# A change to a kernel

A Trainium2 kernel in raw Bass. Each change is traced through the code before it is run; then its result is given, and at the end why.

## The inputs

From the reference program:

~~~python
kernel_name = 'mk_adaln_ffn_d1_seqx_r4_c95fc1'
~~~

The reference program's inputs, by name, type and shape:

~~~text
x: float32 [32, 64, 1024]
itok_B_8_3872: int32 [32]
L0_cond_log_dt: float32 [64]
L0_cond_C: float32 [64, 64, 2]
L0_cond_log_A_real: float32 [64, 64]
L0_cond_A_imag: float32 [64, 64]
L0_cond_D: float32 [64]
L0_ffn_gate_qweight: int32 [128, 2752]
L0_ffn_gate_scales: float16 [8, 2752]
L0_ffn_gate_zeros: int32 [8, 344]
L0_ffn_up_qweight: int32 [128, 2752]
L0_ffn_up_scales: float16 [8, 2752]
L0_ffn_up_zeros: int32 [8, 344]
L0_ffn_down_qweight: int32 [344, 1024]
L0_ffn_down_scales: float16 [22, 1024]
L0_ffn_down_zeros: int32 [22, 128]
~~~

## The kernel

This version passes the check below. Parts that the changes do not touch are left out, as marked.

~~~python
from contextlib import ExitStack
import numpy as np
import concourse.bass as bass
from concourse import mybir
F32 = mybir.dt.float32
F32R = mybir.dt.float32r
F16 = mybir.dt.float16
BF16 = mybir.dt.bfloat16
I32 = mybir.dt.int32
U16 = mybir.dt.uint16
ALU = mybir.AluOpType
ACT = mybir.ActivationFunctionType
P = 128
B, H, L = 32, 64, 1024
NS = 64
HID, INTER, PACK, GROUP = 1024, 2752, 8, 128
KT = L // P
# ... lines 18 to 30 stand in the diff
TAIL = NT - 1
M_TAIL = INTER - TAIL * P
TILES = 2 * NT
NH = HID // P
ROWS = G * NT
LAG = 11
QRING = 4
# ... lines 38 to 40 left out
TWO_PI = 2 * np.pi
PI1 = 6.28125
PI2 = float(np.float32(int((TWO_PI - PI1) * 2 ** 21) / 2 ** 21))
PI3 = float(np.float32(TWO_PI - PI1 - PI2))
LN2 = float(np.log(2))
LN2_1 = 0.693359375
LN2_2 = float(np.float32(LN2 - LN2_1))
PI_BELOW = float(np.nextafter(np.float32(np.pi), np.float32(0)))
C_B, C_A, C_LCOL = 0, 32, 64
C_OFFR, C_OFFR_T, C_OFFL, C_OFFL_T, C_NHPI = 72, 73, 74, 75, 76
# ... lines 51 to 59 stand in the diff
    t[:, C_OFFL] = np.where(real, np.pi / 2, np.pi)
    t[:, C_OFFL_T] = np.where(real, 0.25, 0.5)
# ... lines 62 to 68 stand in the diff
    def inc(self, ins):
        ins.then_inc(self.sem, 1)
        self.n += 1
    def value(self):
        return self.n
def is_tail(tau):
    return tau % NT == TAIL
# ... lines 76 to 79 left out
def down_at(tau, hid):
    n = NH * tau + hid
    return n + turns_before(n)
# ... lines 83 to 86 left out
def load_at(m, tau):
    if m in ("g", "u"):
        return "gu".index(m) if tau == 0 else 2 * tau + full_before(tau) - 1 + "gu".index(m)
    ahead = 0 if tau + 1 == TILES else 1 if is_tail(tau + 1) else 2
    return 2 * tau + full_before(tau + 1) + 1 + ahead
# ... lines 92 to 97 stand in the diff
            return ctx.enter_context(nc.sbuf_tensor(name, shape, dt))
        def sem(name):
            return ctx.enter_context(nc.semaphore(name))
        pair = [ctx.enter_context(nc.psum_tensor(f"pair{i}", [P, 2, 512], F32)) for i in range(4)]
        bank = [pair[i // 2][:, i % 2, :] for i in range(8)]
# ... lines 103 to 116 stand in the diff
            k_sb = sbo("k_sb", [32, HC, 32])
            par = sbo("par", [P, 4, H])
            zero = sbo("zero", [H, P])
            ident = sbo("ident", [P, P])
            with ExitStack() as early:
                def sbe(name, shape, dt=F32):
                    return early.enter_context(nc.sbuf_tensor(name, shape, dt))
                logs = sbe("logs", [H, 1 + NS])
                exps = sbe("exps", [H, 1 + NS])
                power = sbe("power", [H, 1 + NS])
                power_i = sbe("power_i", [H, 1 + NS], I32)
                rest = sbe("rest", [H, 1 + NS])
                c_in = sbe("c_in", [H, NS, 2])
                ai_in = sbe("ai_in", [H, NS])
                dt, eA = exps[:, 0:1], exps[:, 1:1 + NS]
                (are, are_arg, aim, exp_are, half_aim, arg_s, arg_c, sn, cs, em1, t1, t2, t3, zr, zi, inv) = (
                    sbe(n, [H, NS]) for n in ("are", "are_arg", "aim", "exp_are", "half_aim", "arg_s", "arg_c", "sn",
                                              "cs", "em1", "t1", "t2", "t3", "zr", "zi", "inv"))
            y_nat = sbo("y_nat", [P, 2, KT, P])
            tab = sbo("tab", [P, C_N])
# ... lines 137 to 143 stand in the diff
            s_rows = sbo("s_rows", [P, 3, 2, P], F16)
            s_full = sbo("s_full", [P, 3, 2, P])
            s_none = sbo("s_none", [P, 2, 2, P])
            s_inv = s_none[:].rearrange("p m a n -> p (m a n)")[:, 0:2 * ROWS].rearrange("p (m r) -> p m r", m=2)
            z_rows = sbo("z_rows", [P, 3, 2, P // PACK], I32)
            z_one = sbo("z_one", [P, 3, 2, P], BF16)
        with ExitStack() as half_2:
            y2 = half_2.enter_context(nc.sbuf_tensor("y2", [P, KT, HALF], F32))
        o16 = sb("o16", [P, NH, HALF], F16)
        x_fin = sb("x_fin", [P, 4, HID])
        acc = sb("acc", [P, NH, HALF])
        sil = sb("sil", [P, 2, 512])
        mid_h = sb("mid_h", [P, 2, HALF], F32R)
        mid_l = sb("mid_l", [P, 2, HALF], F32R)
        w = {m: [None, sb(f"w{m}1", [P, G, P], F32R)] for m in ("g", "u")}
        w["d"] = [sb("wd0", [P, HID], F32R), None]
        q_in = [sb(f"q_in{i}", [P, G, P], I32) for i in range(2)]
        w["g"][0], w["u"][0] = sb("wg0", [P, G, P], F32R), sb("wu0", [P, G, P], F32R)
        z_in = [sb(f"z_in{i}", [P, G, P], BF16) for i in range(2)]
        q_in += [sb(f"q_in{i}", [P, G, P], I32) for i in range(2, QRING)]
        z_in += [sb(f"z_in{i}", [P, G, P], BF16) for i in range(2, QRING)]
        w["d"][1] = sb("wd1", [P, HID], F32R)
        ai_loaded, c_loaded, d_loaded = sem("ai_loaded"), sem("c_loaded"), sem("d_loaded")
        tab_in, ident_in_sb, lens_in = sem("tab_in"), sem("ident_in_sb"), sem("lens_in")
        x_loaded = [sem(f"x_loaded{i}") for i in range(NG)]
        logs_in, u_all_ready = sem("logs_in"), sem("u_all_ready")
        t_loaded = [sem(f"t_loaded{i}") for i in range(TRING)]
        k_stored, zero_stored, const_ready = sem("k_stored"), sem("zero_stored"), sem("const_ready")
        dve_step = sem("dve_step")
# ... lines 173 to 185 stand in the diff
        q_loaded = [sem(f"q_loaded{i}") for i in range(QRING)]
        q_shifted, centered = sem("q_shifted"), sem("centered")
        gate_mm, gate_scaled, up_mm, up_scaled = sem("gate_mm"), sem("gate_scaled"), sem("up_mm"), sem("up_scaled")
        mid_done, midh_done, midl_done = sem("mid_done"), sem("midh_done"), sem("midl_done")
        down_mm, down_taken = sem("down_mm"), sem("down_taken")
        x2_cast, x2_split = sem("x2_cast"), sem("x2_split")
        o16_done = [sem("o16_done0"), sem("o16_done1")]
        x_fin_in = [sem(f"x_fin_in{i}") for i in range(8)]
        out_ready, out_stored = sem("out_ready"), [sem(f"out_stored{i}") for i in range(4)]
        gate_ps, down_ps, up_ps = pair[0], [pair[1], pair[2]], pair[3]
        def x_rows(g):
            return bass.AP(x.tensor, g * (HG * L), [[H * L, B], [L, HG], [1, L]])
        def x_in(g):
            return u_all[:, g].rearrange("p c r -> p (c r)")
        def x_slot(hf, tt):
            if hf == 1 and tt >= 4:
                return q_in[tt - 4][:].rearrange("p g n -> p (g n)").bitcast(F32)
# ... lines 203 to 205 left out
        def _(sp):
            sp.dma_start(logs[:, 0:1], log_dt.rearrange("(h o) -> h o", o=1)).then_inc(logs_in, 16)
            sp.dma_start(logs[:, 1:1 + NS], log_A).then_inc(logs_in, 16)
            sp.dma_start(ai_in[:], A_imag).then_inc(ai_loaded, 16)
            sp.dma_start(tab[:], ctab).then_inc(tab_in, 16)
            sp.dma_start(x_in(0), x_rows(0)).then_inc(x_loaded[0], 16)
            sp.dma_start(ident[:], ident_in).then_inc(ident_in_sb, 16)
# ... lines 213 to 219 stand in the diff
            sp.wait_ge(zero_stored, 16)
# ... lines 221 to 227 stand in the diff
                for hh in range(HG):
# ... lines 229 to 235 stand in the diff
                for m, s in ((0, gs), (1, us)):
                    sp.dma_start(s_rows[:, m, 0, :],
                                 bass.AP(s.tensor, 0, [[P, 16], [INTER, G], [1, P]])).then_inc(rows_in, 16)
                    sp.dma_start(s_rows[0:5 * G, m, 1, :],
                                 bass.AP(s.tensor, 16 * P, [[P, 5], [INTER, G], [1, P]])).then_inc(rows_in, 16)
                    sp.dma_start(s_rows[5 * G:6 * G, 0, 1, M_TAIL * m:M_TAIL * m + M_TAIL],
                                 bass.AP(s.tensor, TAIL * P, [[INTER, G], [1, M_TAIL]])).then_inc(rows_in, 16)
                sp.dma_start(s_rows[:, 2, 0, :], bass.AP(ds.tensor, 0, [[P, P], [1, P]])).then_inc(rows_in, 16)
                sp.dma_start(s_rows[0:ROWS - P, 2, 1, :],
                             bass.AP(ds.tensor, P * P, [[P, ROWS - P], [1, P]])).then_inc(rows_in, 16)
                zw, row = P // PACK, INTER // PACK
                for m, z in ((0, gz), (1, uz)):
                    sp.dma_start(z_rows[:, m, 0, :],
                                 bass.AP(z.tensor, 0, [[zw, 16], [row, G], [1, zw]])).then_inc(rows_in, 16)
                    sp.dma_start(z_rows[0:5 * G, m, 1, :],
                                 bass.AP(z.tensor, 16 * zw, [[zw, 5], [row, G], [1, zw]])).then_inc(rows_in, 16)
                    sp.dma_start(z_rows[5 * G:6 * G, 0, 1, zw // 2 * m:zw // 2 * m + zw // 2],
                                 bass.AP(z.tensor, TAIL * zw, [[row, G], [1, zw // 2]])).then_inc(rows_in, 16)
                sp.dma_start(z_rows[:, 2, 0, :], bass.AP(dz.tensor, 0, [[zw, P], [1, zw]])).then_inc(rows_in, 16)
                sp.dma_start(z_rows[0:ROWS - P, 2, 1, :],
                             bass.AP(dz.tensor, P * zw, [[zw, ROWS - P], [1, zw]])).then_inc(rows_in, 16)
            sp.dma_start(shifts[:], stab).then_inc(shifts_in, 16)
# ... lines 258 to 314 stand in the diff
                if tau + 1 < TILES:
                    load_weights("g", tau + 1)
                    if not is_tail(tau + 1):
                        load_weights("u", tau + 1)
                load_weights("d", tau)
                if tau == NT + 1:
                    sp.wait_ge(x2_split, KT)
# ... lines 322 to 337 left out
            sp.wait_ge(centered, loads)
# ... lines 339 to 343 left out
                else:
                    sp.wait_ge(down_taken, turn_at(1, tt // 2) + 1)
                store_out(1, tt)
            for tt in range(4):
# ... lines 348 to 358 stand in the diff
                pool.tensor_tensor(xs[:, 1, :, here], y_nat[:, g % 2], xs[:, 0, :, here].bitcast(F32), ALU.subtract
                                   ).then_inc(x1_split, 1)
            def split_mid(tau):
                n = M_TAIL if is_tail(tau) else P
                pool.wait_ge(mid_done, tau + 1)
                if tau >= 2:
                    pool.wait_ge(down_mm, down_at(tau - 2, NH - 1) + 1)
# ... lines 366 to 373 stand in the diff
                                   ).then_inc(x2_split, 1)
            def cast_out(hid):
                pool.wait_ge(x2_split, KT)
                pool.wait_ge(down_taken, down_at(TAIL, hid) + 1)
                pool.tensor_copy(o16[:, hid, :], acc[:, hid, :]).then_inc(o16_done[0], 1)
            for tau in range(TILES):
                if tau == TAIL:
# ... lines 381 to 383 left out
                if tau == TAIL:
# ... lines 385 to 392 left out
        def _(act):
            act.wait_ge(ident_in_sb, 16)
            act.copy(ident16[:], ident[:]).then_inc(ident16_ready, 1)
# ... lines 396 to 403 left out
            def functions_right(c):
                n = CHUNKS[c][1]
                act.wait_ge(f_args, c * 5 + 4)
                act.activation(e_r[:, 0:n], e_r[:, 0:n], ACT.Exp).then_inc(f_done, 1)
                act.wait_ge(f_args, c * 5 + 5)
                act.activation(e_l[:, 0:n], e_l[:, 0:n], ACT.Exp).then_inc(f_done, 1)
                act.wait_ge(f_args, c * 5 + 6)
                act.activation(s_r[:, 0:n], s_r[:, 0:n], ACT.Sin).then_inc(f_done, 1)
            def functions_left(c):
                n = CHUNKS[c][1]
                act.wait_ge(f_args, c * 5 + 7)
# ... lines 415 to 457 stand in the diff
                        functions_right(c)
                    if c < NCH and g % 4 == 1:
                        functions_left(c)
                    if g < HALF_G:
                        act.wait_ge(y_ready, 2 * g + 2)
                        act.copy(xs[:, 0, :, P * g:P * g + P], y_nat[:, g % 2]).then_inc(x1_cast, 1)
            def scale_gate(tau, g):
                hf, t = divmod(tau, NT)
                for tb in range(2):
                    act.wait_ge(gate_mm, 2 * (G * tau + g) + tb + 1)
                    act.activation(gate_ps[:, tb, :], gate_ps[:, tb, :], ACT.Copy,
                                   scale=ratio[:, 0, G * t + g:G * t + g + 1]).then_inc(gate_scaled, 1)
            def take_gate(tau):
                hf, t = divmod(tau, NT)
                if tau:
                    act.wait_ge(midl_done, tau)
                n, to = (M_TAIL, P - M_TAIL) if t == TAIL else (P, 0)
                for tb in range(2):
                    act.wait_ge(gate_mm, 2 * (G * tau + G - 1) + tb + 1)
                    act.activation(sil[to:to + n, tb, :], gate_ps[0:n, tb, :], ACT.Silu,
                                   scale=ratio[0:n, 0, G * t + G - 1:G * t + G]).then_inc(gate_scaled, 1)
            def scale_up(tau, g):
                hf, t = divmod(tau, NT)
                for tb in range(2):
                    act.wait_ge(up_mm, 2 * (G * full_before(tau) + g) + tb + 1)
                    act.activation(up_ps[:, tb, :], up_ps[:, tb, :], ACT.Copy,
                                   scale=ratio[:, 1, G * t + g:G * t + g + 1]).then_inc(up_scaled, 1)
            for tau in range(TILES):
                for g in range(G):
# ... lines 487 to 490 left out
                    if tau == TAIL:
                        act.copy(xs[:, 0, g, :], y2[:, g, :]).then_inc(x2_cast, 1)
                    if g < G - 1 and not is_tail(tau):
                        scale_up(tau, g)
            for hid in range(NH):
                act.wait_ge(down_taken, down_at(TILES - 1, hid) + 1)
                act.copy(o16[:, hid, :], acc[:, hid, :]).then_inc(o16_done[1], 1)
        @block.vector
        def _(dve):
# ... lines 500 to 575 left out
            def wide(v, c):
                h0, n = CHUNKS[c]
# ... lines 578 to 580 left out
            def arguments(c):
                n = CHUNKS[c][1]
                if c:
                    dve.wait_ge(lr_ready, c)
                    dve.wait_ge(k_mm, c)
                dve.tensor_tensor(e_r[:, 0:n], wide(0, c), exponents(C_B, c), ALU.mult).then_inc(f_args, 1)
                dve.tensor_tensor(e_l[:, 0:n], wide(0, c), exponents(C_A, c), ALU.mult).then_inc(f_args, 1)
                dve.tensor_tensor(th_r[:, 0:n], wide(1, c), exponents(C_B, c), ALU.mult)
                do(dve.tensor_tensor(th_l[:, 0:n], wide(1, c), exponents(C_A, c), ALU.mult))
# ... lines 590 to 596 left out
            def reduce_right(c):
                n = CHUNKS[c][1]
                reduce(s_r[:, 0:n], th_r[:, 0:n], turns[:, 0:n], C_OFFR, C_OFFR_T)
                dve.tensor_scalar(s_r[:, 0:n], s_r[:, 0:n], -PI_BELOW, None, ALU.max).then_inc(f_args, 1)
            def reduce_left(c):
                n = CHUNKS[c][1]
                a, b = p_1[:, 0:n], p_2[:, 0:n]
                reduce(a, th_l[:, 0:n], turns[:, 0:n], C_OFFL, C_OFFL_T)
                do(dve.tensor_scalar(a, a, -PI_BELOW, None, ALU.max))
                do(dve.scalar_tensor_tensor(out=b, in0=a, scalar=-1.0, in1=a, op0=ALU.mult, op1=ALU.max))
                dve.sem_inc(f_args, 2)
            def combine(c):
                n = CHUNKS[c][1]
                a, b = p_1[:, 0:n], p_2[:, 0:n]
                dve.wait_ge(f_done, c * 5 + 8)
                dve.tensor_tensor(right[:, 0:n], e_r[:, 0:n], s_r[:, 0:n], ALU.mult)
                do(dve.tensor_tensor(a, a, wide(2, c), ALU.mult))
                do(dve.tensor_tensor(b, b, wide(3, c), ALU.mult))
                do(dve.tensor_tensor(a, a, b, ALU.subtract))
                dve.tensor_tensor(left[:, 0:n], a, e_l[:, 0:n], ALU.mult).then_inc(lr_ready, 1)
            def take_kernel(c):
                h0, n = CHUNKS[c]
                dve.wait_ge(k_mm, c + 1)
# ... lines 620 to 627 stand in the diff
                for k in range(2):
                    here = 0 if g < HALF_G else P * (g - HALF_G)
                    rows = y_nat[:, g % 2] if g < HALF_G else y2[:]
                    dve.wait_ge(conv_mm, g * HG + 2 * k + 2)
                    dve.tensor_tensor(
                        rows[:, :, here:here + P].rearrange("p c (b h) -> p h c b", h=HG)[:, 2 * k:2 * k + 2],
                        conv_ps[g % 2][k].rearrange("p (h c b) -> p h c b", h=2, c=KT),
                        bass.AP(mask_t[:].tensor, 0, [[KT * B, P], [0, 2], [B, KT], [1, B]]),
                        ALU.mult).then_inc(y_ready, 1)
            def unpack_rows():
                dve.wait_ge(rows_in, 16 * 16)
                words = z_rows[:].bitcast(U16).rearrange("p m a w -> p (m a w)")
                raw = z_one[:].bitcast(U16).rearrange("p m a n -> p (m a n)")
                for a in range(4):
                    ins = dve.tensor_scalar(raw.rearrange("p (w a) -> p w a", a=4)[:, :, a], words, 4 * a, 15,
                                            ALU.logical_shift_right, ALU.bitwise_and)
                do(ins)
                dve.tensor_scalar(z_one[:].rearrange("p m a n -> p (m a n)"), raw, 1.0, None, ALU.add
                                  ).then_inc(z_ready, 1)
                do(dve.tensor_scalar(s_none[:], s_rows[:, 0:2], 0.0, TINY, ALU.is_equal, ALU.mult))
                dve.tensor_copy(s_full[:, 2], s_rows[:, 2]).then_inc(s_ready, 1)
                dve.tensor_tensor(s_full[:, 0:2], s_rows[:, 0:2], s_none[:], ALU.add).then_inc(s_ready, 1)
            def take_scales():
                dve.wait_ge(s_turned, 1)
                do(dve.tensor_copy(s_turn[:, 0:2], s_ps[0].rearrange("p (m r) -> p m r", m=2)[:, :, 0:ROWS]))
                do(dve.tensor_copy(s_turn[:, 2], s_ps[1][:, 0:ROWS]))
                do(dve.reciprocal(s_inv, s_turn[:, 0:2]))
                by_group = [v.rearrange("p m (t g) -> p (m t) g", g=G) for v in (ratio[:], s_turn[:, 0:2], s_inv)]
                do(dve.tensor_tensor(by_group[0][:, :, 0:G - 1], by_group[1][:, :, 0:G - 1], by_group[2][:, :, 1:G],
                                     ALU.mult),
# ... lines 658 to 680 stand in the diff
                    dve.wait_ge(up_mm, 2 * G * full_before(tau - 1))
# ... lines 682 to 689 stand in the diff
            def multiply(tau):
                hf, t = divmod(tau, NT)
                dve.wait_ge(gate_scaled, 2 * G * (tau + 1))
                if t == TAIL:
                    n0 = P - M_TAIL
                    dve.scalar_tensor_tensor(out=sil[0:M_TAIL], in0=gate_ps[n0:P],
# ... lines 696 to 701 left out
            def take_down(tau, hid):
                hf, t = divmod(tau, NT)
                at = down_at(tau, hid)
                ps = down_ps[at % 2][:].rearrange("p a b -> p (a b)")
                scale = s_down[:, NH * t + hid:NH * t + hid + 1]
                dve.wait_ge(down_mm, at + 1)
                if t == 0:
                    if hf == 1:
                        dve.wait_ge(o16_done[0], hid + 1)
                    dve.tensor_scalar(acc[:, hid, :], ps, scale, None, ALU.mult).then_inc(down_taken, 1)
                else:
                    dve.wait_ge(down_taken, down_at(tau - 1, hid) + 1)
                    dve.scalar_tensor_tensor(out=acc[:, hid, :], in0=ps, scalar=scale, in1=acc[:, hid, :],
                                             op0=ALU.mult, op1=ALU.add).then_inc(down_taken, 1)
            def finish(hf, j):
                at = turn_at(hf, j)
                dve.wait_ge(down_mm, at + 1)
                for i in range(2):
                    tt = 2 * j + i
                    dve.wait_ge(x_fin_in[tt if hf else tt % 4], 48 if hf and tt < 4 else 16 if hf else 16 * (tt // 4 + 1))
                    to = x_slot(hf, tt)
                    dve.tensor_tensor(to, down_ps[at % 2][:, i, :].bitcast(F16), to, ALU.add
                                      ).then_inc(out_ready if i == 0 else down_taken, 1)
            dve.wait_ge(tab_in, 16)
            arguments(0)
            reduce_right(0)
            reduce_left(0)
            combine(0)
            dve.wait_ge(lens_in, 16)
            do(dve.tensor_copy(lens[:], lens_i[:]))
# ... lines 732 to 767 stand in the diff
                        multiply(tau - 1)
                    n = G * tau + g - LAG
                    if n >= 0:
# ... lines 771 to 773 left out
                    if tau + 1 < TILES:
                        if g == 1:
                            shift("g", tau + 1)
# ... lines 777 to 783 left out
                    if g == 5:
                        shift("d", tau)
                    if g == 6:
                        center("d", tau)
# ... lines 788 to 790 left out
            for j in range(4):
                finish(1, j)
        @block.tensor
# ... lines 794 to 814 stand in the diff
                if c:
                    pe.wait_ge(k_sb_ready, c)
                for h in range(CHUNKS[c][1]):
                    mm = pe.matmul(k_ps[0:32, 32 * h:32 * h + 32], left[:, h, :], right[:, h, :],
                                   start=True, stop=True)
                mm.then_inc(k_mm, 1)
# ... lines 821 to 840 stand in the diff
            def turn_scales():
                pe.wait_ge(s_ready, 2)
                for m in range(3):
                    to = s_ps[m // 2][:, 256 * (m % 2):256 * (m % 2) + ROWS]
                    pe.transpose(to[:, 0:P], s_full[:, m, 0, :], ident[:])
# ... lines 846 to 861 stand in the diff
                if g == 0:
                    pe.wait_ge(centered, load_at("g", tau) + 1)
                    if tau == 0:
                        pe.wait_ge(x1_split, HALF_G)
                    if tau and is_tail(tau - 1):
# ... lines 867 to 869 left out
                for tb in range(2):
                    if G * tau + g:
                        pe.wait_ge(gate_scaled, 2 * (G * tau + g) - 1 + tb)
                    for part in range(2):
                        mm = pe.matmul(gate_ps[:, tb, :], w["g"][tau % 2][:, g, :],
                                       xs[:, part, g, 512 * tb:512 * tb + 512],
                                       start=g == 0 and part == 0, stop=part == 1, skip_group_check=g > 0)
                    mm.then_inc(gate_mm, 1)
            def up(tau, g):
# ... lines 879 to 882 left out
                for tb in range(2):
                    if g:
                        pe.wait_ge(up_scaled, 2 * ((G - 1) * full_before(tau) + g) - 1 + tb)
                    for part in range(2):
                        mm = pe.matmul(up_ps[:, tb, :], w["u"][tau % 2][:, g, :],
                                       xs[:, part, g, 512 * tb:512 * tb + 512],
# ... lines 889 to 904 stand in the diff
                if j == 0:
                    pe.wait_ge(o16_done[hf], NH)
                    pe.wait_ge(ident16_ready, 1)
                pe.wait_ge(down_taken, at - 1)
                for i in range(2):
                    to = down_ps[at % 2][:, i, :].bitcast(F16)
                    for hid in range(NH):
                        mm = pe.transpose(to[:, P * hid:P * hid + P],
                                          o16[:, hid, P * (2 * j + i):P * (2 * j + i) + P], ident16[:])
                mm.then_inc(down_mm, 1)
            pe.wait_ge(y_ready, 2 * NG)
# ... lines 916 to 940 left out
        args.append(nc.dram_tensor(name, a.shape, mybir.dt.from_np(a.dtype), kind="ExternalInput").ap())
# ... lines 942 to 950 left out
~~~

## The check

Each version is built for the chip and then run in the instruction-level simulator with its race detector on. The run must end, and the outputs must be finite and agree with the reference within bounds. A version can fail by a data race, a semaphore race, a deadlock, NaN or inf, wrong values, a read of memory that it has not written, or a refusal by the build. The simulator fills memory that was never written with NaN and refuses most reads of bytes that still belong to an earlier tile. The race detector takes semaphore waits and drains, with what follows from them, as order. Queue order serves between TensorE's matmuls and transposes, except in the row-tile case below; on another engine it does not order a compute instruction's write after an earlier compute instruction's read, whatever the distance. It also counts as data races, when nothing orders them, two engines on one PSUM bank and 32-partition quadrant, reads included; two matmuls from different row tiles of one tiling mode into one bank and quadrant; and two Pool instructions in which different Q7 cores both read or both write the same 16 partitions, the cores being counted from each operand's start partition. A wait on an engine's compute instruction covers its earlier compute instructions. Most reads of SBUF or PSUM bytes last written under another tensor's name are refused, padding included.

## Change 1, to the kernel above

~~~diff
--- before.py
+++ after.py
@@ -18,13 +18,13 @@
 HG = 4
 NG = H // HG
 HC = 16
-CHUNKS = ((0, 4), (4, 4), (8, 8), (16, 16), (32, 16), (48, 16))
+CHUNKS = ((0, 8), (8, 8), (16, 16), (32, 16), (48, 16))
 NCH = len(CHUNKS)
-AHEAD = 3
+AHEAD = 2
 TOK = B * H
 HALF = TOK // 2
 HALF_G = NG // 2
-KPAD = P + L
+KPAD = L + P
 TRING = 8
 G = 8
 NT = 22
@@ -51,9 +51,9 @@
 C_N = 80
 def const_table():
     t = np.zeros((P, C_N), np.float32)
-    t[:, C_B:C_B + 32] = np.arange(32)
-    t[:, C_A:C_A + 32] = 32 * np.arange(32)
-    t[:, C_LCOL:C_LCOL + KT] = P * np.arange(KT)[None, :] + np.arange(P)[:, None]
+    t[:, C_B:C_B + 32] = np.arange(32)[::-1]
+    t[:, C_A:C_A + 32] = 32 * np.arange(32)[::-1]
+    t[:, C_LCOL:C_LCOL + KT] = P * np.arange(KT)[None, :] + np.arange(P)[::-1, None]
     real = np.arange(P) < NS
     t[:, C_OFFR] = np.where(real, np.pi / 2, 0)
     t[:, C_OFFR_T] = np.where(real, 0.25, 0)
@@ -62,7 +62,8 @@
     t[:, C_NHPI] = -np.pi / 2
     return t
 def shift_table():
-    return (4 * (np.arange(P) % PACK)).astype(np.int32)[:, None]
+    p = np.arange(P)
+    return (4 * np.stack([(P - 1 - p) % PACK, p % PACK], 1)).astype(np.int32)
 class Count:
     def __init__(self, sem):
         self.sem, self.n = sem, 0
@@ -92,6 +93,7 @@
 def build_program(nc, x, itok, log_dt, C, log_A, A_imag, D, gq, gs, gz, uq, us, uz, dq, ds, dz,
                   ctab, stab, ident_in, out):
     kpad = nc.dram_tensor("kernel_padded", (H, KPAD), F32, kind="Internal").ap()
+    rows_back = nc.dram_tensor("rows_backwards", (2, HID // PACK, INTER), I32, kind="Internal").ap()
     zscr = nc.dram_tensor("zeros_plus_one", (3, ROWS, P), BF16, kind="Internal").ap()
     with ExitStack() as ctx:
         def sb(name, shape, dt=F32):
@@ -103,14 +105,13 @@
         xs = sb("xs", [P, 2, KT, HALF], F32R)
         ratio = sb("ratio", [P, 2, ROWS])
         s_down = sb("s_down", [P, ROWS])
-        shifts = sb("shifts", [P, 1], I32)
+        shifts = sb("shifts", [P, 2], I32)
         ident16 = sb("ident16", [P, P], F16)
         with ExitStack() as over:
             def sbo(name, shape, dt=F32):
                 return over.enter_context(nc.sbuf_tensor(name, shape, dt))
             u_all = sbo("u_all", [P, NG, KT, P])
             toep = sbo("toep", [P, TRING, L])
-            x_rev = toep[:, 4:8, :]
             (e_r, e_l, th_r, th_l, turns, s_r, p_1, p_2) = (
                 sbo(n, [P, HC, 32]) for n in ("e_r", "e_l", "th_r", "th_l", "turns", "s_r", "p_1", "p_2"))
             right, left = th_r, th_l
@@ -137,7 +138,7 @@
             lens_i = sbo("lens_i", [P, B], I32)
             lens = sbo("lens", [P, B])
             mask_t = sbo("mask_t", [P, KT, B])
-            d_row = sbo("d_row", [1, H])
+            d_row = sbo("d_row", [32, H])
             with ExitStack() as once:
                 par_h = once.enter_context(nc.sbuf_tensor("par_h", [H, 4, 2, NS], F32))
             s_turn = sbo("s_turn", [P, 3, ROWS])
@@ -173,13 +174,13 @@
         f_args, f_done = sem("f_args"), sem("f_done")
         par_ready, par_turned = sem("par_ready"), sem("par_turned")
         lr_ready, k_mm, k_sb_ready = sem("lr_ready"), sem("k_mm"), sem("k_sb_ready")
-        rev_ready = sem("rev_ready")
+        d_clear, rows_back_in = sem("d_clear"), sem("rows_back_in")
         u_turned, conv_mm, y_ready = sem("u_turned"), sem("conv_mm"), sem("y_ready")
         x1_cast, x1_split = sem("x1_cast"), sem("x1_split")
         rows_clear, rows_in, s_ready, s_turned = sem("rows_clear"), sem("rows_in"), sem("s_ready"), sem("s_turned")
         z_ready, z_stored, shifts_in, ident16_ready = (
             sem("z_ready"), sem("z_stored"), sem("shifts_in"), sem("ident16_ready"))
-        turn_ps = [bank[0:2], bank[2:4]]
+        turn_ps = bank[0:2]
         conv_ps = [bank[2:4], bank[4:6]]
         k_ps, par_ps = bank[6], bank[7]
         s_ps = bank[0:2]
@@ -213,7 +214,8 @@
             sp.dma_start(x_in(1), x_rows(1)).then_inc(x_loaded[1], 16)
             sp.dma_start(c_in[:], C).then_inc(c_loaded, 16)
             sp.dma_start(x_in(2), x_rows(2)).then_inc(x_loaded[2], 16)
-            sp.dma_start(d_row[:], D.rearrange("(o h) -> o h", o=1)).then_inc(d_loaded, 16)
+            sp.wait_ge(d_clear, 1)
+            sp.dma_start(d_row[31:32, :], D.rearrange("(o h) -> o h", o=1)).then_inc(d_loaded, 16)
             sp.dma_start(lens_i[:], bass.AP(itok.tensor, 0, [[0, P], [1, B]])).then_inc(lens_in, 16)
             for g in range(3, NG):
                 sp.dma_start(x_in(g), x_rows(g)).then_inc(x_loaded[g], 16)
@@ -221,7 +223,7 @@
             def store_kernels(c):
                 h0, n = CHUNKS[c]
                 sp.wait_ge(k_sb_ready, c + 1)
-                dst = bass.AP(kpad.tensor, h0 * KPAD + P, [[32, 32], [KPAD, n], [1, 32]])
+                dst = bass.AP(kpad.tensor, h0 * KPAD, [[32, 32], [KPAD, n], [1, 32]])
                 sp.dma_start(dst, k_sb[:, 0:n, :]).then_inc(k_stored, 16)
                 sp.wait_ge(k_stored, 16 * (c + 1))
             def load_toeplitz(g):
@@ -229,7 +231,7 @@
                     slot = HG * (g % 2) + hh
                     if g >= 2:
                         sp.wait_ge(conv_mm, (g - 2) * HG + hh + 1)
-                    src = bass.AP(kpad.tensor, (g * HG + hh) * KPAD + 1, [[1, P], [1, L]])
+                    src = bass.AP(kpad.tensor, (g * HG + hh) * KPAD, [[1, P], [1, L]])
                     sp.dma_start(toep[:, slot, :], src).then_inc(t_loaded[slot], 16)
             def load_rows():
                 sp.wait_ge(rows_clear, 2)
@@ -258,57 +260,72 @@
             load_rows()
             store_kernels(0)
             load_toeplitz(0)
+            load_toeplitz(1)
             store_kernels(1)
-            sp.wait_ge(u_turned, NG)
-            load_toeplitz(1)
-            store_kernels(2)
-            sp.wait_ge(z_ready, 1)
-            for part, n in ((0, P), (1, ROWS - P)):
-                sp.dma_start(zscr[:, P * part:P * part + n, :].rearrange("m r n -> r m n"),
-                             z_one[0:n, :, part, :]).then_inc(z_stored, 16)
-            for g in range(NG - 2):
-                if g % 4 == 2 and AHEAD + g // 4 < NCH:
-                    store_kernels(AHEAD + g // 4)
-                load_toeplitz(g + 2)
             loads = 0
+            def turn_rows(r):
+                for e, q in ((0, gq), (1, uq)):
+                    sp.dma_start(bass.AP(rows_back.tensor, (e * (HID // PACK) + 15 - r) * INTER,
+                                         [[16 * INTER, G], [INTER // 2, 2], [1, INTER // 2]]),
+                                 bass.AP(q.tensor, r * INTER, [[16 * INTER, G], [INTER // 2, 2], [1, INTER // 2]])
+                                 ).then_inc(rows_back_in, 16)
             def load_weights(m, tau):
                 nonlocal loads
                 hf, t = divmod(tau, NT)
-                slot, n = loads % QRING, P
+                slot = loads % QRING
                 if loads >= QRING:
                     sp.wait_ge(centered, loads - QRING + 1)
                 loads += 1
                 rows = 16 * INTER
-                if m == "d":
-                    n = M_TAIL if t == TAIL else P
-                    sp.dma_start(q_in[slot][0:n].rearrange("p g n -> p (g n)"),
-                                 bass.AP(dq.tensor, 16 * t * HID, [[HID, n // PACK], [0, PACK], [1, HID]])
+                if m == "d" and t == TAIL:
+                    for part in range(2):
+                        sp.dma_start(q_in[slot][M_TAIL * part:M_TAIL * part + M_TAIL].rearrange("p g n -> p (g n)"),
+                                     bass.AP(dq.tensor, 16 * t * HID, [[HID, M_TAIL // PACK], [0, PACK], [1, HID]])
+                                     ).then_inc(q_loaded[slot], 16)
+                elif m == "d":
+                    sp.dma_start(q_in[slot][:].rearrange("p g n -> p (g n)"),
+                                 bass.AP(dq.tensor, 16 * t * HID, [[HID, P // PACK], [0, PACK], [1, HID]])
                                  ).then_inc(q_loaded[slot], 16)
                 elif t == TAIL:
-                    for e, q in ((0, gq), (1, uq)):
+                    for e in range(2):
                         for g in range(G):
                             sp.dma_start(q_in[slot][:, g, M_TAIL * e:M_TAIL * e + M_TAIL],
-                                         bass.AP(q.tensor, P * t + rows * g,
+                                         bass.AP(rows_back.tensor, e * (HID // PACK) * INTER + P * t + rows * g,
                                                  [[INTER, 16], [0, PACK], [1, M_TAIL]])
                                          ).then_inc(q_loaded[slot], 16)
                 else:
-                    q = gq if m == "g" else uq
+                    e = "gu".index(m)
                     for g in range(G):
                         sp.dma_start(q_in[slot][:, g, :],
-                                     bass.AP(q.tensor, P * t + rows * g, [[INTER, 16], [0, PACK], [1, P]])
+                                     bass.AP(rows_back.tensor, e * (HID // PACK) * INTER + P * t + rows * g,
+                                             [[INTER, 16], [0, PACK], [1, P]])
                                      ).then_inc(q_loaded[slot], 16)
-                sp.dma_start(z_in[slot][0:n].rearrange("p g n -> p (g n)"),
-                             bass.AP(zscr.tensor, ("gud".index(m) * ROWS + G * t) * P, [[0, n], [1, G * P]])
+                sp.dma_start(z_in[slot][:].rearrange("p g n -> p (g n)"),
+                             bass.AP(zscr.tensor, ("gud".index(m) * ROWS + G * t) * P, [[0, P], [1, G * P]])
                              ).then_inc(q_loaded[slot], 16)
+            for g in range(NG - 2):
+                if g % 4 == 2 and AHEAD + g // 4 < NCH:
+                    store_kernels(AHEAD + g // 4)
+                if g == NG - 4:
+                    sp.wait_ge(k_mm, NCH)
+                    sp.wait_ge(z_stored, 32)
+                    sp.wait_ge(rows_back_in, 16 * 32)
+                    load_weights("g", 0)
+                    load_weights("u", 0)
+                load_toeplitz(g + 2)
+                if g < 8:
+                    for r in (2 * g, 2 * g + 1):
+                        turn_rows(r)
+                if g == 5:
+                    sp.wait_ge(z_ready, 1)
+                    for part, n in ((0, P), (1, ROWS - P)):
+                        sp.dma_start(zscr[:, P * part:P * part + n, :].rearrange("m r n -> r m n"),
+                                     z_one[0:n, :, part, :]).then_inc(z_stored, 16)
             def load_x(hf, tt):
                 sp.dma_start(x_slot(hf, tt), x_rows(hf * HALF_G + tt)).then_inc(x_fin_in[tt if hf else tt % 4], 16)
             def store_out(hf, tt):
                 dst = bass.AP(out.tensor, (hf * HALF_G + tt) * (HG * L), [[H * L, B], [L, HG], [1, L]])
                 sp.dma_start(dst, x_slot(hf, tt)).then_inc(out_stored[tt % 4], 16)
-            sp.wait_ge(k_mm, NCH)
-            sp.wait_ge(z_stored, 32)
-            load_weights("g", 0)
-            load_weights("u", 0)
             sp.wait_ge(y_ready, 2 * NG)
             sp.wait_ge(x1_split, HALF_G)
             for tau in range(TILES):
@@ -348,11 +365,12 @@
                 sp.wait_ge(out_stored[tt], 16 * 4)
         @block.gpsimd
         def _(pool):
+            pool.memset(d_row[:], 0.0).then_inc(d_clear, 1)
             pool.memset(zero[:], 0.0).then_inc(const_ready, 1)
             pool.memset(s_rows[:], 1.0).then_inc(rows_clear, 1)
             pool.memset(z_rows[:], 0).then_inc(rows_clear, 1)
             pool.wait_ge(const_ready, 1)
-            pool.dma_start(kpad[:, 0:P], zero[:]).then_inc(zero_stored, 16)
+            pool.dma_start(kpad[:, L:KPAD], zero[:]).then_inc(zero_stored, 16)
             for g in range(HALF_G):
                 pool.wait_ge(x1_cast, g + 1)
                 here = slice(P * g, P * g + P)
@@ -366,8 +384,10 @@
                 whole = sil[0:n].rearrange("p a b -> p (a b)")
                 pool.tensor_copy(mid_h[0:n, tau % 2], whole).then_inc(midh_done, 1)
                 pool.wait_ge(midh_done, tau + 1)
-                pool.tensor_tensor(mid_l[0:n, tau % 2], whole, mid_h[0:n, tau % 2].bitcast(F32), ALU.subtract
-                                   ).then_inc(midl_done, 1)
+                low = mid_h[M_TAIL:P, tau % 2] if is_tail(tau) else mid_l[:, tau % 2]
+                pool.tensor_tensor(low, whole, mid_h[0:n, tau % 2].bitcast(F32), ALU.subtract).then_inc(midl_done, 1)
+                if is_tail(tau):
+                    pool.wait_ge(midl_done, tau + 1)
             def split_x2(kt):
                 pool.wait_ge(x2_cast, kt + 1)
                 pool.tensor_tensor(xs[:, 1, kt, :], y2[:, kt, :], xs[:, 0, kt, :].bitcast(F32), ALU.subtract
@@ -415,43 +435,24 @@
                 act.activation(p_1[:, 0:n], p_1[:, 0:n], ACT.Sin).then_inc(f_done, 1)
                 act.wait_ge(f_args, c * 5 + 8)
                 act.activation(p_2[:, 0:n], p_2[:, 0:n], ACT.Sin, bias=tab[:, C_NHPI:C_NHPI + 1]).then_inc(f_done, 1)
-            def reverse(g):
-                act.wait_ge(x_loaded[g], 16)
-                if g >= 4:
-                    act.wait_ge(u_turned, g - 3)
-                act.copy(x_rev[:, g % 4, :].rearrange("p (c l) -> p c l", c=KT)[:, :, ::-1],
-                         x_in(g).rearrange("p (c l) -> p c l", c=KT)).then_inc(rev_ready, 1)
             def take_turned(g):
-                act.wait_ge(u_turned, g + 1)
                 for k in range(2):
+                    act.wait_ge(u_turned, 2 * g + k + 1)
                     act.copy(u_all[:, g, 4 * k:4 * k + 4, :].rearrange("p c (h b) -> p c h b", h=HG),
-                             turn_ps[g % 2][k].rearrange("p (c b h) -> p c h b", c=4, h=HG)).then_inc(u_all_ready, 1)
-            reverse(0)
-            reverse(1)
+                             turn_ps[k].rearrange("p (c b h) -> p c h b", c=4, h=HG)).then_inc(u_all_ready, 1)
+            take_turned(0)
             functions_first(0)
-            reverse(2)
-            take_turned(0)
-            reverse(3)
             take_turned(1)
             functions_first(1)
             functions_first(2)
-            for g in range(4, 7):
-                reverse(g)
-                take_turned(g - 2)
+            for g in range(2, 8):
+                take_turned(g)
             functions_right(0)
             functions_left(0)
-            for g in range(7, 11):
-                reverse(g)
-                take_turned(g - 2)
+            for g in range(8, NG):
+                take_turned(g)
             functions_right(1)
             functions_left(1)
-            for g in range(11, NG):
-                reverse(g)
-                take_turned(g - 2)
-            for g in range(NG - 2, NG):
-                take_turned(g)
-            functions_right(2)
-            functions_left(2)
             for g in range(NG):
                 for c in (AHEAD + g // 4,):
                     if c < NCH and g % 4 == 0:
@@ -620,8 +621,8 @@
                 if c > 0:
                     dve.wait_ge(k_stored, c * 16)
                 do(dve.tensor_copy(k_sb[:, 0:n], k_ps[0:32, 0:32 * n].rearrange("p (h b) -> p h b", h=n)))
-                d_piece = bass.AP(d_row[:].tensor, h0, [[H, 1], [1, n], [1, 1]])
-                dve.tensor_tensor(k_sb[0:1, 0:n, 0:1], k_sb[0:1, 0:n, 0:1], d_piece, ALU.add).then_inc(k_sb_ready, 1)
+                d_piece = bass.AP(d_row[:].tensor, h0, [[H, 32], [1, n], [1, 1]])
+                dve.tensor_tensor(k_sb[:, 0:n, 31:32], k_sb[:, 0:n, 31:32], d_piece, ALU.add).then_inc(k_sb_ready, 1)
             def take_conv(g):
                 if 2 <= g < HALF_G:
                     dve.wait_ge(x1_split, g - 1)
@@ -658,23 +659,20 @@
                    dve.tensor_copy(by_group[0][:, :, G - 1:G], by_group[1][:, :, G - 1:G]),
                    dve.tensor_copy(s_down[:], s_turn[:, 2]))
             loads = 0
-            def shift_weights(n=P):
+            def shift_weights(m):
                 nonlocal loads
                 slot = loads % QRING
-                slot_loads = loads // QRING
                 dve.wait_ge(q_loaded[slot], q_due[slot])
                 loads += 1
-                dve.tensor_scalar(q_in[slot][0:n], q_in[slot][0:n], shifts[0:n, 0:1], 15,
+                dve.tensor_scalar(q_in[slot][:], q_in[slot][:], shifts[:, m == "d":1 + (m == "d")], 15,
                                   ALU.logical_shift_right, ALU.bitwise_and).then_inc(q_shifted, 1)
             q_due = [0] * QRING
             def shift(m, tau):
-                n = M_TAIL if m == "d" and is_tail(tau) else P
-                parts = 2 if m == "d" else 2 * G + 1 if is_tail(tau) else G + 1
+                parts = (1 if m == "d" else G) * (1 + is_tail(tau)) + 1
                 q_due[loads % QRING] += 16 * parts
-                shift_weights(n)
+                shift_weights(m)
             def center(m, tau):
                 slot = (loads - 1) % QRING
-                n = M_TAIL if m == "d" and is_tail(tau) else P
                 if tau >= 2 and m == "g":
                     dve.wait_ge(gate_mm, 2 * G * (tau - 1))
                 if tau >= 2 and m == "u":
@@ -682,8 +680,7 @@
                 if tau >= 2 and m == "d":
                     dve.wait_ge(down_mm, down_at(tau - 2, NH - 1) + 1)
                 dve.wait_ge(q_shifted, loads)
-                to = w[m][tau % 2][0:n]
-                q, z = q_in[slot][0:n], z_in[slot][0:n]
+                to, q, z = w[m][tau % 2][:], q_in[slot][:], z_in[slot][:]
                 if m == "d":
                     q, z = q.rearrange("p g n -> p (g n)"), z.rearrange("p g n -> p (g n)")
                 dve.tensor_tensor(to, q, z, ALU.subtract).then_inc(centered, 1)
@@ -732,36 +729,32 @@
             for c in range(KT):
                 dve.tensor_scalar(mask_t[:, c, :], lens[:], col(C_LCOL + c), None, ALU.is_gt)
             dve.wait_ge(d_loaded, 16)
-            for c in range(AHEAD):
-                if c:
+            take_kernel(0)
+            arguments(1)
+            reduce_right(1)
+            reduce_left(1)
+            combine(1)
+            take_kernel(1)
+            for g in range(NG):
+                c = AHEAD + g // 4
+                if g % 4 == 0 and c < NCH:
                     arguments(c)
                     reduce_right(c)
+                if g % 4 == 1 and c < NCH:
                     reduce_left(c)
                     combine(c)
-                take_kernel(c)
-            unpack_rows()
-            for hc in range(NG // 4):
-                for q in range(4):
-                    g = hc * 4 + q
-                    c, last = AHEAD + hc, hc == NG // 4 - 1
-                    if q == 0 and not last:
-                        arguments(c)
-                        reduce_right(c)
-                    if q == 1 and not last:
-                        reduce_left(c)
-                    if q == 2 and not last:
-                        take_kernel(c)
-                    if q == 1 and not last:
-                        combine(c)
-                    take_conv(g)
-                    if g == 3:
-                        take_scales()
-                    if last and q in (1, 2):
-                        m = "gu"[q - 1]
-                        if q == 1:
-                            dve.wait_ge(shifts_in, 16)
-                        shift(m, 0)
-                        center(m, 0)
+                if g % 4 == 2 and c < NCH:
+                    take_kernel(c)
+                take_conv(g)
+                if g == 3:
+                    unpack_rows()
+                if g == 5:
+                    take_scales()
+                if g == 13:
+                    dve.wait_ge(shifts_in, 16)
+                if g in (13, 14):
+                    shift("gu"[g - 13], 0)
+                    center("gu"[g - 13], 0)
             for tau in range(TILES):
                 for g in range(G):
                     if g == 0 and tau:
@@ -794,21 +787,23 @@
         def _(pe):
             pe.wait_ge(ident_in_sb, 16)
             def turn(g):
-                pe.wait_ge(rev_ready, g + 1)
-                if g >= 2:
-                    pe.wait_ge(u_all_ready, g * 2 - 2)
-                for c in range(KT):
-                    mm = pe.transpose(turn_ps[g % 2][c // 4][:, P * (c % 4):P * (c % 4) + P],
-                                      x_rev[:, g % 4, P * c:P * c + P], ident[:])
-                mm.then_inc(u_turned, 1)
-            for g in range(5):
+                for k in range(2):
+                    if k == 0:
+                        pe.wait_ge(x_loaded[g], 16)
+                    if g:
+                        pe.wait_ge(u_all_ready, 2 * g + k - 1)
+                    for c in range(4 * k, 4 * k + 4):
+                        mm = pe.transpose(turn_ps[k][:, P * (c % 4):P * (c % 4) + P], x_in(g)[:, P * c:P * c + P],
+                                          ident[:])
+                    mm.then_inc(u_turned, 1)
+            for g in range(8):
                 turn(g)
             pe.wait_ge(par_ready, 8)
             for v in range(4):
                 mm = pe.transpose(par_ps[:, v * H:(v + 1) * H], par_h[:, v, :, :].rearrange("p n s -> p (n s)"),
                                   ident[0:H, 0:H])
             mm.then_inc(par_turned, 1)
-            for g in range(5, 8):
+            for g in range(8, 13):
                 turn(g)
             def multiply_kernel(c):
                 pe.wait_ge(lr_ready, c + 1)
@@ -821,20 +816,22 @@
             def convolve(hc, q):
                 g, half_ = hc * 4 + q, q % 2
                 for hh in range(HG):
-                    if g == 1 and hh == 1:
-                        multiply_kernel(2)
-                    if q == 2 and hh == 1 and AHEAD + hc < NCH:
+                    if g == 0 and hh == 2:
+                        multiply_kernel(1)
+                    if q == 2 and hh == 2 and AHEAD + hc < NCH:
                         multiply_kernel(AHEAD + hc)
                     n = HG * g + hh
                     slot, k = n % TRING, hh // 2
                     pe.wait_ge(t_loaded[slot], 16 * (n // TRING + 1))
+                    if hh == 0:
+                        pe.wait_ge(u_all_ready, 2 * g + 2)
                     if hh % 2 == 0 and g >= 2:
                         pe.wait_ge(y_ready, g * 2 + k - 3)
                     base = 256 * (hh % 2)
                     for d in range(KT):
                         mm = pe.matmul(
                             conv_ps[half_][k][:, base + B * d:base + 256],
-                            toep[:, slot, P * d:P * d + P],
+                            toep[:, slot, P * (KT - 1 - d):P * (KT - d)],
                             u_all[:, g, 0:KT - d, B * hh:B * hh + B],
                             start=(d == 0), stop=(d == KT - 1))
                     mm.then_inc(conv_mm, 1)
@@ -846,16 +843,12 @@
                     mm = pe.transpose(to[:, P:ROWS], s_full[0:ROWS - P, m, 1, :], ident[0:ROWS - P, 0:ROWS - P])
                 mm.then_inc(s_turned, 1)
             multiply_kernel(0)
-            for g in range(8, 12):
+            for g in range(13, NG):
                 turn(g)
-            multiply_kernel(1)
-            for g in range(12, NG):
-                turn(g)
-            pe.wait_ge(u_all_ready, 2 * NG)
             for hc in range(NG // 4):
                 for q in range(4):
                     convolve(hc, q)
-                    if hc == 0 and q == 2:
+                    if g == 4:
                         turn_scales()
             def gate(tau, g):
                 hf, t = divmod(tau, NT)
@@ -889,16 +882,18 @@
                                        start=g == 0 and part == 0, stop=part == 1, skip_group_check=g > 0)
                     mm.then_inc(up_mm, 1)
             def down(tau, hid):
-                n, at = M_TAIL if is_tail(tau) else P, down_at(tau, hid)
+                at = down_at(tau, hid)
                 if hid == 0:
                     pe.wait_ge(centered, load_at("d", tau) + 1)
                     pe.wait_ge(midl_done, tau + 1)
                 if at >= 2:
                     pe.wait_ge(down_taken, at - 1)
+                parts = (mid_h,) if is_tail(tau) else (mid_h, mid_l)
                 for tb in range(2):
-                    for part, mid in enumerate((mid_h, mid_l)):
-                        mm = pe.matmul(down_ps[at % 2][:, tb, :], w["d"][tau % 2][0:n, P * hid:P * hid + P],
-                                       mid[0:n, tau % 2, 512 * tb:512 * tb + 512], start=part == 0, stop=part == 1)
+                    for part, mid in enumerate(parts):
+                        mm = pe.matmul(down_ps[at % 2][:, tb, :], w["d"][tau % 2][:, P * hid:P * hid + P],
+                                       mid[:, tau % 2, 512 * tb:512 * tb + 512],
+                                       start=part == 0, stop=part == len(parts) - 1)
                 mm.then_inc(down_mm, 1)
             def turn_out(hf, j):
                 at = turn_at(hf, j)
~~~

### Trace

1. The diff in order.
- CHUNKS shrinks to five entries and AHEAD becomes 2.
- The constant table is reversed, and `shifts` has two columns.
- DRAM tensor `rows_back` is added and `x_rev` removed. `d_row` grows to 32 partitions.
- Semaphores `d_clear` and `rows_back_in` replace `rev_ready`. `turn_ps` becomes banks 0 and 1.
- SP: D load into row 31, kernel store at offset 0, Toeplitz source at offset 0, `turn_rows`, reworked `load_weights`, and a moved `zscr` store.
- Pool: memset of `d_row`, zero pad at the end of `kpad`, tail `low` into `mid_h[64:128]`.
- ACT: `reverse` removed, `take_turned` waits per bank.
- DVE: bias added at column 31, whole-tile shift and center, new schedule with `unpack_rows` at g=3 and `take_scales` at g=5.
- PE: `turn` per bank, `multiply_kernel(1)` inside group 0, Toeplitz slices reversed, `turn_scales` under a new condition, tail `down` with one part.

2. `d_row`: do rows 0 to 30 hold written data? Pool runs `pool.memset(d_row[:], 0.0).then_inc(d_clear, 1)`. SP waits for `d_clear` 1 and then loads row 31 with `d_loaded`. DVE waits `d_loaded` 16 before `take_kernel(0)`. The DMA follows the memset and DVE follows the DMA, so both writers are covered. The add adds 0 on rows 0 to 30 and D on row 31, column 31. With both exponent tables reversed, that element is l=0, stored at kpad index 31*32+31 = 1023.

3. Toeplitz indices: kpad[j] holds K[1023-j] for j<1024, and zeros lie at 1024 to 1151. Row p of `toep` reads kpad[p+m]. For d=0 the slice is m=896..1023, so element (p,m') is kpad[896+p+m'], that is K[127-p-m']. The input rows p are no longer reversed, so output row m' carries position 127-m'. The mask column `np.arange(P)[::-1]` agrees. For p+m'>127 the pad supplies zero. The pad store is awaited through `zero_stored` before the kernels are loaded. This closes.

4. `turn`: bank k of group g is written after `u_all_ready` reaches 2g+k-1. ACT's copy of (g-1,k) is increment 2(g-1)+k+1 = 2g+k-1. For g=1,k=0 that is 1; for g=15,k=1 it is 30. The copy itself waits `u_turned` 2g+k+1, and the bank's transposes come before that increment. In `u_all[:, g]`, the k=0 copy overwrites chunks 0 to 3 while PE reads chunks 4 to 7 for bank 1, if the chunks are laid as [c, r]. `x_in(g)` is `p c r`, so the chunks are disjoint. Closed.

5. Startup cycle: PE does turns 0 to 7, which need ACT `take_turned` up to 6 and 7. ACT interleaves `functions_first` 0 to 2, whose inputs come from loads and possibly from DVE lines that are left out. PE then waits `par_ready`, does turns 8 to 12, and reaches `multiply_kernel(0)`. ACT's `functions_right(0)` follows `take_turned(7)`, which precedes the parameter transpose only by work already issued. DVE `combine(0)` needs f_done 8, given by ACT before `take_turned(8)`. PE turns 9 to 12 need ACT copies of groups 8 and later, which come after `functions_left(0)`, and that needs only DVE and `par_turned`. No cycle appears.

6. Kernel chunks: chunk 0 has heads 0 to 7, groups 0 and 1, both loaded after `store_kernels(0)`. `store_kernels(1)` needs `k_mm` 2 on DVE. PE gives it at g=0, hh=2, after two heads whose Toeplitz slots are loaded already. Chunk 2 (heads 16 to 31) is multiplied at g=2, hh=2, taken by DVE before `take_conv(2)`, and stored before SP loads group 4. Chunk 4 is multiplied at g=10 and stored before group 12 is loaded. The order holds.

7. `rows_back`: 16 values of r times two tensors is 32 DMAs, matching `16 * 32`. Row 16G'+r goes to 16G'+15-r. The loops g=0..7 issue r=0..15. SP waits for all of them at g=12. `z_stored` 32 comes from two stores at g=5. Counts agree.

8. When is `turn_scales` issued? The PE text is `for g in range(13, NG): turn(g)`, followed by `for hc in range(NG // 4): for q in range(4): convolve(hc, q)` and `if g == 4: turn_scales()`. NG is 64/4 = 16. Does anything set g to 4 in that loop? The loop variables are hc and q. Inside `convolve`, `g, half_ = hc * 4 + q, q % 2` assigns a local of that function and leaves the enclosing g alone. `turn(g)` takes g as a parameter. After the last turn loop the enclosing g is 15. At hc=0,q=0 the test is 15 == 4; at hc=1,q=0, the intended trip, it is again 15 == 4; at hc=3,q=3 it is the same. `turn_scales()` is never traced.

9. Who then increments `s_turned`? The printed increment is `mm.then_inc(s_turned, 1)` inside `turn_scales`. Without the call it stays 0. On DVE the loop is `for g in range(NG)`, so there g is real. After `take_conv(5)`, `if g == 5: take_scales()` runs `dve.wait_ge(s_turned, 1)`, which cannot pass.

10. Consequence: DVE stops with `y_ready` at 12. PE convolves groups 6 and 7, then group 8 k=0 waits for `y_ready` 2*8-3 = 13 and stops. SP stalls on `conv_mm` for later Toeplitz loads, and ACT waits for y_ready. Nothing frees DVE.

11. Remaining places. Tail `down`: `mid_h` 0:64 holds the high part and 64:128 the low part, with dq rows loaded to both halves, so one K=128 product gives both. Pool's in-place output starts at partition 64 on cores other than the readers' 0 to 3; `midh_done` is awaited first. Tail shift and z cover all 128 rows. `shifts` has columns reversed for g/u and plain for d, which suits the reversed row order. None of these is reached before the stop.

12. Weighing: no earlier race or build refusal appears on the printed lines. The missing `turn_scales()` is certain on every schedule, because g stays 15 at trace time. The forecast is that DVE waits for ever on `s_turned` and the run hangs.

Verdict before the run: it deadlocks (chance of passing: 3 in 100).

### Result

The version deadlocked.

~~~text
DeadlockException: Deadlock detected!
simulate(): machine quiescent with 29 timeline(s) still parked — deadlock:
  core 0 I-1360: parked on SemWait { wait: SyncWait { sync_type: semaphore, id: 148, ant_name: Some("x1_cast"), wait_mode: sem_ge_imm, wait_value: Some(7), wait_reg: None }, receive_overhead_ns: 35 }
  core 0 I-1750: parked on SemWait { wait: SyncWait { sync_type: semaphore, id: 147, ant_name: Some("y_ready"), wait_mode: sem_ge_imm, wait_value: Some(14), wait_reg: None }, receive_overhead_ns: 8 }
[cut]
~~~

## Trying a fix

Steps 8 to 10 found this fault. With DVE held at `s_turned`, `y_ready` stays 12. I-1750's 14 is `take_conv(6)`'s total, which ACT awaits before its `x1_cast` copy for g=6; I-1360's 7 is Pool's wait for that copy.

~~~diff
--- before.py
+++ after.py
@@ -849,5 +849,5 @@
                 for q in range(4):
                     convolve(hc, q)
-                    if g == 4:
+                    if hc == 1 and q == 0:
                         turn_scales()
             def gate(tau, g):
~~~

`turn_scales()` is now issued once, after group 4, and DVE asks for it after group 5. Its `s_ready` wait follows `combine(1)`, whose `f_done` wait of 13 covers ACT's last copies out of banks 0 and 1, so reusing them is ordered. `ident` is read well before the weight loads at g=12. The risk left is a second fault in the later stages, which the hang hid, chiefly the tail's joined product. Chance of passing: 87 in 100.

The patched version passed the check.

The pass confirms that `turn_scales()` is issued in time and that nothing hidden failed this check; the patched version was not run on a chip. The patch cures the fault. It gives up no overlap or part of the change, since the call stands where `g == 4` meant it. The order of `ident` before the g=12 weight loads rests on a printed wait: SP awaits `k_mm` at `NCH`, which is 5, and PE gives the fifth increment in group 10, after `turn_scales()` has been issued. No other printed guard in the PE block reads the stale `g`.

## Why change 1 failed

The deciding rule is from the code: Python scope at trace time, and a semaphore wait with no increment. A chip would be harmed too: the Trainium skill's page "Debugging Trainium Hangs" names an unsatisfiable set of semaphore waits as a cause of a kernel hang (not run). The passing kernel before the change used `if hc == 0 and q == 2:`, whose names were live loop variables.

The trace in hindsight. The forecast was right; steps 8 and 9 decided it, with the right cause. Step 10 is false in "group 8 k=0 waits for `y_ready` 2*8-3 = 13 and stops": `t_loaded[0]` at 16 * 5 = 80 is awaited first and never comes, as SP parks in `store_kernels(3)`. "SP stalls on `conv_mm`" is false for the same reason: the wait is `k_sb_ready` 4, given by `take_kernel(3)` on DVE at g=6. Step 11 is false in "on cores other than the readers' 0 to 3": counted from start partition 64, those 64 partitions are also cores 0 to 3. Step 5 is false in "up to 6 and 7": the last wait of `turn(7)` is `u_all_ready` 14, the second copy of `take_turned(6)`, so `take_turned(7)` is not needed; it also leans on left-out lines. The patched version's pass settles the open doubts on start-up order, indices and the tail for this check.

To carry over. When a call is moved and its guard rewritten, check that each loop index in the guard is bound by a loop around it and not left over from an earlier loop, then confirm that every wait on the call's semaphore still has an increment.
